# A change to a kernel

A Trainium2 kernel in Tile for eight cores. Each change is traced through the code before it is run; then its result is given, and at the end why.

## The inputs

From the reference program:

~~~python
kernel_name = 'mk_conv_attn_hybrid_d2_conv_nchw512_r2_e1adaa'
~~~

The reference program's inputs, by name, type and shape, before any split over the cores:

~~~text
x: bfloat16 [4, 256, 32, 32]
L0_conv_wk: bfloat16 [128, 256]
L0_conv_bk: bfloat16 [128]
L0_conv_wv: bfloat16 [128, 256]
L0_conv_bv: bfloat16 [128]
L0_conv_wq: bfloat16 [128, 256]
L0_conv_bq: bfloat16 [128]
L0_conv_wwg: bfloat16 [128, 128]
L0_conv_bn1_g: bfloat16 [128]
L0_conv_bn1_b: bfloat16 [128]
L0_conv_bn1_m: bfloat16 [128]
L0_conv_bn1_v: bfloat16 [128]
L0_conv_wout: bfloat16 [256, 128]
L0_conv_bout: bfloat16 [256]
L0_conv_bn2_g: bfloat16 [256]
L0_conv_bn2_b: bfloat16 [256]
L0_conv_bn2_m: bfloat16 [256]
L0_conv_bn2_v: bfloat16 [256]
L1_attn_w_qkv: bfloat16 [256, 768]
L1_attn_w_out: bfloat16 [256, 256]
L1_attn_b_out: bfloat16 [256]
L1_ffn_Wr: bfloat16 [256, 8]
L1_ffn_W1: bfloat16 [8, 256, 1024]
L1_ffn_b1: bfloat16 [8, 1024]
L1_ffn_W2: bfloat16 [8, 1024, 256]
L1_ffn_b2: bfloat16 [8, 256]
~~~

## The kernel

This version passes the check below.

~~~python
import numpy as np
import ml_dtypes
import concourse.bass as bass
from concourse import mybir
from concourse.kernels.custom_comms.operand import get_peer_info
from concourse.libnrt import PhysicalAddress, logical_to_physical_core_id
BF = mybir.dt.bfloat16
F32 = mybir.dt.float32
F32R = mybir.dt.float32r
I32 = mybir.dt.int32
I16 = mybir.dt.int16
U32 = mybir.dt.uint32
AF = mybir.ActivationFunctionType
ALU = mybir.AluOpType
AX = mybir.AxisListType
ET = mybir.EngineType
def input_shard_spec():
    return {"x": (("core_a", "core_b"), None, None, None)}
def kernel(tc, ins, outs):
    nc = tc.nc
    out = outs[0]
    mm = nc.tensor.matmul
    V_, A_, G_ = nc.vector, nc.scalar, nc.gpsimd
    cst = np.zeros((128, 532), dtype=np.float32)
    cst[:, 0:128] = np.eye(128)
    cst[:, 128:256] = np.triu(np.ones((128, 128)), 1)
    cst[:, 256:384] = np.eye(128) - 1.0 / 256.0
    cst[:, 384:512] = -1.0 / 256.0
    cst[:, 512:520] = 1.0 / 256.0
    cst[:, 520:528] = np.arange(8)[None, :]
    cst[:, 528:532] = np.kron(np.eye(4), np.ones((32, 1)))
    cst_d = nc.inline_tensor(cst.astype(ml_dtypes.bfloat16), name="cst_table")
    with (
        tc.sbuf_pool(name="cp", bufs=1) as cp,
        tc.sbuf_pool(name="wp", bufs=1) as wp,
        tc.psum_pool(name="pp", bufs=1) as psum,
        tc.manual_schedule(engines={ET.PE, ET.DVE, ET.Activation, ET.Pool}),
    ):
        names = iter(range(10 ** 6))
        def bank(b, shape=(128, 512), dtype=F32):
            return psum.tile(list(shape), dtype, name=f"b{b}_{next(names)}", offset=2048 * b)
        xf = ins["x"][0].rearrange("(g p) h w -> p g (h w)", p=128)
        xb = cp.tile([128, 2, 1024], BF, name="xb")
        cstt = cp.tile([128, 532], BF, name="cstt")
        wkvq = cp.tile([128, 3, 256], BF, name="wkvq")
        pra = cp.tile([2, 128], BF, name="pra")
        bkr = cp.tile([1, 128], BF, name="bkr")
        prb = cp.tile([16, 128], BF, name="prb")
        prc = cp.tile([80, 128], BF, name="prc")
        wout = cp.tile([128, 2, 128], BF, name="wout")
        wwg = cp.tile([128, 128], BF, name="wwg")
        wqkv = cp.tile([128, 2, 768], BF, name="wqkv")
        awo = cp.tile([128, 2, 256], BF, name="awo")
        wr = cp.tile([128, 2, 8], BF, name="wr")
        def row(k, n=1):
            return ins[k][:].rearrange("(g p) -> g p", g=n)
        nc.sync.dma_start(out=wkvq[:, 2], in_=ins["L0_conv_wq"][:, :])
        nc.scalar.dma_start(out=cstt[:, 0:128], in_=cst_d[:, 0:128])
        G_.dma_start(out=pra[1:2, :], in_=row("L0_conv_bq"))
        nc.sync.dma_start(out=xb[:, :, 0:512], in_=xf[:, :, 0:512])
        nc.scalar.dma_start(out=xb[:, :, 512:1024], in_=xf[:, :, 512:1024])
        G_.dma_start(out=wkvq[:, 1], in_=ins["L0_conv_wv"][:, :])
        nc.scalar.dma_start(out=wqkv[:], in_=ins["L1_attn_w_qkv"][:, :].rearrange("(g p) f -> p g f", p=128))
        nc.sync.dma_start(out=pra[0:1, :], in_=row("L0_conv_bv"))
        G_.dma_start(out=wkvq[:, 0], in_=ins["L0_conv_wk"][:, :])
        nc.sync.dma_start(out=bkr[:], in_=row("L0_conv_bk"))
        G_.dma_start(out=cstt[:, 128:532], in_=cst_d[:, 128:532])
        rows = {"bn1_v": (3, 1), "bn2_v": (12, 2), "bn1_g": (0, 1), "bn2_g": (6, 2), "bn1_b": (1, 1), "bn1_m": (2, 1),
                "bout": (4, 2), "bn2_b": (8, 2), "bn2_m": (10, 2)}
        for k, (r, n) in rows.items():
            eng = G_ if k in ("bn1_b", "bn1_m", "bout") else nc.sync
            eng.dma_start(out=prb[r:r + n, :], in_=row("L0_conv_" + k, n))
        nc.sync.dma_start(out=prb[14:16, :], in_=row("L1_attn_b_out", 2))
        nc.sync.dma_start(out=wout[:], in_=ins["L0_conv_wout"][:, :].rearrange("(g p) c -> p g c", p=128))
        G_.dma_start(out=wwg[:], in_=ins["L0_conv_wwg"][:, :])
        nc.sync.dma_start(out=wr[:], in_=ins["L1_ffn_Wr"][:, :].rearrange("(g p) f -> p g f", p=128))
        nc.sync.dma_start(out=prc[0:64, :], in_=ins["L1_ffn_b1"][:, :].rearrange("e (m p) -> (e m) p", p=128))
        nc.sync.dma_start(out=awo[:], in_=ins["L1_attn_w_out"][:, :].rearrange("(g p) f -> p g f", p=128))
        nc.sync.dma_start(out=prc[64:80, :], in_=ins["L1_ffn_b2"][:, :].rearrange("e (c p) -> (e c) p", p=128))
        A_.preload_act_table_set("natural_log_exp_and_others")
        ident = cstt[:, 0:128]
        tri = cstt[:, 128:256]
        cen = cstt[:, 256:384]
        neg = cstt[:, 384:512]
        inv256 = cstt[:, 512:513]
        iota8 = cstt[:, 520:528]
        heads = cstt[:, 528:532]
        iota2 = cp.tile([128, 1024], I16, name="iota2")
        G_.iota(iota2[:], [[2, 1024]], base=0, channel_multiplier=0, allow_small_or_imprecise_dtypes=True)
        hb_pool = G_.partition_id() % 2
        onesb = cp.tile([128, 128], BF, name="onesb")
        V_.memset(onesb[:], 1.0)
        xg = [cp.tile([128, 1536], BF, name=f"xg{k}") for k in range(2)]
        for k in range(2):
            V_.memset(xg[k][:, 1024:1536], 0.0)
        hb_dve = V_.partition_id() % 2
        pid_sp = nc.sync.partition_id()
        eps5 = cp.tile([128, 1], F32, name="eps5")
        V_.memset(eps5[:], 1e-5)
        ln16 = cp.tile([128, 1], F32, name="ln16")
        V_.memset(ln16[:], -float(np.log(16.0)))
        yes = [cp.tile([128, 2, 512], BF, name=f"ye{i}") for i in range(2)]
        for y_ in yes:
            V_.memset(y_[:], 0.0)
        W1 = wp.tile([128, 8, 2, 1024], BF, name="W1")
        W2 = wp.tile([128, 8, 8, 256], BF, name="W2")
        every = [[wp.tile([128, 8, 256], BF, name=f"every{c}{h}") for h in range(2)] for c in range(2)]
        tb = cp.tile([128, 2, 1024], BF, name="tb")
        tbo = cp.tile([128, 2, 512], BF, name="tbo")
        wc = cp.tile([128, 2, 768], BF, name="wc")
        wrc = cp.tile([128, 2, 2, 8], BF, name="wrc")
        prf = cp.tile([128, 96], F32, name="prf")
        bvq = cp.tile([128, 2], F32, name="bvq")
        QT = cp.tile([128, 2, 512], BF, name="QT")
        KT = cp.tile([128, 2, 1024], BF, name="KT")
        KTs = cp.tile([128, 256], BF, name="KTs")
        Vt = cp.tile([128, 8, 256], BF, name="Vt")
        OT = cp.tile([128, 2, 512], BF, name="OT")
        t2 = [cp.tile([128, 512], BF, name=f"t2{c}") for c in range(2)]
        sq2 = [cp.tile([128, 512], BF, name=f"sq2{c}") for c in range(2)]
        with (
            tc.sbuf_pool(name="s1p", bufs=1) as sp,
            tc.sbuf_pool(name="s1e", bufs=8) as ep,
            tc.sbuf_pool(name="atp", bufs=14) as ap_,
            tc.sbuf_pool(name="ato", bufs=1) as ao_,
        ):
            psw = bank(7)
            for i in range(8):
                mm(psw[:], lhsT=onesb[:], rhs=xg[0][:, 1024:1536], start=True, stop=True)
            identr = sp.tile([128, 128], F32R, name="identr")
            G_.tensor_copy(identr[:], ident)
            wT = sp.tile([128, 3, 256], BF, name="wT")
            def wtrans(i, b):
                pt = bank(b, (128, 256), BF)
                for g in range(2):
                    nc.tensor.transpose(pt[:, g * 128:(g + 1) * 128], wkvq[:, i, g * 128:(g + 1) * 128], ident)
                V_.tensor_copy(wT[:, i], pt[:])
            vr = sp.tile([128, 1024], F32R, name="vr")
            qr = sp.tile([128, 1024], F32R, name="qr")
            def proj(i, s, b):
                pq = bank(b)
                for g in range(2):
                    mm(pq[:], lhsT=wT[:, i, g * 128:(g + 1) * 128], rhs=xb[:, g, s * 512:(s + 1) * 512], start=(g == 0), stop=(g == 1))
                return pq
            wtrans(2, 6)
            psb = bank(4, (128, 2), BF)
            nc.tensor.transpose(psb[:], pra[:], ident[0:2, 0:2])
            V_.tensor_copy(bvq[:], psb[:])
            wtrans(1, 7)
            pq0 = proj(2, 0, 0)
            A_.activation(qr[:, 0:512], pq0[:], AF.Identity, bias=bvq[:, 1:2])
            pq1 = proj(2, 1, 1)
            V_.tensor_scalar(qr[:, 512:1024], pq1[:], bvq[:, 1:2], None, op0=ALU.add)
            pv0 = proj(1, 0, 2)
            A_.activation(vr[:, 0:512], pv0[:], AF.Identity, bias=bvq[:, 0:1])
            wtrans(0, 5)
            pv1 = proj(1, 1, 3)
            A_.activation(vr[:, 512:1024], pv1[:], AF.Identity, bias=bvq[:, 0:1])
            kT = sp.tile([128, 8, 128], F32, name="kT")
            Sb = [4, 0, 2]
            Es, rzs = {}, {}
            Ss = {}
            def smm(nb):
                S = Ss[nb] = bank(Sb[nb % 3], (128, 1024))
                for s in range(2):
                    sl = slice(s * 512, s * 512 + 512)
                    mm(S[:, sl], lhsT=vr[:, nb * 128:(nb + 1) * 128], rhs=qr[:, sl], start=True, stop=True)
            def sexp(nb):
                nm = ep.tile([128, 1], F32, name="nm")
                V_.tensor_reduce(nm[:], Ss[nb][:], axis=AX.X, op=ALU.max, negate=True)
                E = ap_.tile([128, 1024], BF, tag="P", name="E")
                Z = ep.tile([128, 1], F32, name="Z")
                A_.activation(E[:], Ss[nb][:], AF.Exp, bias=nm[:], accum_out=Z[:])
                Es[nb] = (E, Z)
            def norm1(nb, eng=G_):
                rz = ep.tile([128, 1], F32, name="rz")
                V_.reciprocal(rz[:], Es[nb][1][:])
                ks = ep.tile([128, 128], BF, name="ks")
                eng.tensor_scalar(ks[:], kT[:, nb], rz[:], None, op0=ALU.mult)
                rzs[nb] = ks
            pks = {}
            def kproj(hf):
                pk = pks[hf] = bank(6 + hf, (128, 4, 128))
                mm(pk[:], lhsT=onesb[0:1, :], rhs=bkr[:].unsqueeze(1).to_broadcast([1, 4, 128]), start=True, stop=False)
                for j in range(4):
                    nb = hf * 4 + j
                    for g in range(2):
                        mm(pk[:, j], lhsT=xb[:, g, nb * 128:(nb + 1) * 128], rhs=wT[:, 0, g * 128:(g + 1) * 128], start=False, stop=(j == 3 and g == 1))
            def kcopy(hf):
                A_.copy(kT[:, hf * 4:hf * 4 + 4].rearrange("p a b -> p (a b)"), pks[hf][:].rearrange("p a b -> p (a b)"))
            def av1(nb):
                for s in range(2):
                    mm(pav[s][:], lhsT=rzs[nb][:], rhs=Es[nb][0][:, s * 512:(s + 1) * 512], start=(nb == 0), stop=(nb == 7))
            sv = cp.tile([128, 3], F32, name="sv")
            s1 = cp.tile([128, 1], F32, name="s1")
            s2 = cp.tile([128, 2], F32, name="s2")
            u = cp.tile([128, 1], F32, name="u")
            ub = cp.tile([128, 1], BF, name="ub")
            wos = sp.tile([128, 2, 128], BF, name="wos")
            wosT = sp.tile([128, 256], BF, name="wosT")
            woT = sp.tile([128, 256], BF, name="woT")
            wcmb = sp.tile([128, 256], BF, name="wcmb")
            bet0 = sp.tile([128, 2], F32, name="bet0")
            beta = sp.tile([128, 2], F32, name="beta")
            def prep1a():
                pp = bank(6, (128, 16), BF)
                nc.tensor.transpose(pp[:], prb[:], ident[0:16, 0:16])
                V_.tensor_copy(prf[:, 0:16], pp[:])
                G_.tensor_copy(sv[:, 0:1], prf[:, 3:4])
                G_.tensor_copy(sv[:, 1:3], prf[:, 12:14])
            def wload():
                G_.tensor_copy(W1[:, :, 0, 0:1], prf[:, 0:8].unsqueeze(2))
                G_.tensor_copy(W2[:, :, 0, 0:1], prf[:, 0:8].unsqueeze(2))
                for e in range(8):
                    nc.sync.dma_start(out=W1[:, e], in_=ins["L1_ffn_W1"][e].rearrange("(k p) h -> p k h", p=128))
                    nc.sync.dma_start(out=W2[:, e], in_=ins["L1_ffn_W2"][e].rearrange("(m p) c -> p m c", p=128))
            def prep1b():
                A_.activation(sv[:], sv[:], AF.Ln, bias=eps5[:])
                A_.activation(sv[:], sv[:], AF.Exp, scale=-0.5)
            def prep1c():
                V_.tensor_mul(s2[:], sv[:, 1:3], prf[:, 6:8])
                V_.tensor_mul(s1[:], sv[:, 0:1], prf[:, 0:1])
            def prep1d(g):
                G_.tensor_scalar(wos[:, g], wout[:, g], s2[:, g:g + 1], None, op0=ALU.mult)
            def prep1e():
                G_.tensor_mul(u[:], prf[:, 2:3], s1[:])
                G_.tensor_sub(ub[:], prf[:, 1:2], u[:])
                G_.tensor_sub(bet0[:], prf[:, 4:6], prf[:, 10:12])
                G_.tensor_mul(bet0[:], bet0[:], s2[:])
                G_.tensor_add(bet0[:], bet0[:], prf[:, 8:10])
            def centre(g, b, o, w, pt=None, q=0):
                pt = pt or bank(b)
                for k in range(2):
                    mm(pt[:, q:q + w], lhsT=(cen if k == g else neg), rhs=wqkv[:, k, o:o + w], start=(k == 0), stop=(k == 1))
                return pt
            smm(0)
            smm(1)
            pcv = bank(7)
            for g in range(2):
                centre(g, 7, 512, 256, pcv, g * 256)
            smm(2)
            kproj(0)
            A_.copy(wc[:, :, 512:768], pcv[:].rearrange("p (g f) -> p g f", g=2))
            sexp(0)
            kcopy(0)
            kproj(1)
            sexp(1)
            kcopy(1)
            smm(3)
            norm1(0)
            sexp(2)
            prep1a()
            pav = [bank(6), bank(7)]
            smm(4)
            av1(0)
            norm1(1)
            sexp(3)
            prep1b()
            smm(5)
            av1(1)
            norm1(2)
            wload()
            sexp(4)
            prep1c()
            smm(6)
            av1(2)
            norm1(3)
            prep1d(0)
            sexp(5)
            smm(7)
            av1(3)
            norm1(4)
            prep1d(1)
            sexp(6)
            av1(4)
            norm1(5)
            prep1e()
            sexp(7)
            po = {}
            def residual(s):
                for g in range(2):
                    po[s, g] = bank(2 * s + g)
                    mm(po[s, g][:], lhsT=ident, rhs=xb[:, g, s * 512:(s + 1) * 512], start=True, stop=False)
            residual(1)
            av1(5)
            pp = bank(4, (128, 256), BF)
            for g in range(2):
                nc.tensor.transpose(pp[:, g * 128:(g + 1) * 128], wos[:, g], ident)
            norm1(6, V_)
            V_.tensor_scalar(woT[:], pp[:], s1[:], None, op0=ALU.mult)
            V_.tensor_copy(wosT[:], pp[:])
            pc = bank(5)
            mm(pc[:, 0:256], lhsT=wwg[:], rhs=woT[:], start=True, stop=True)
            for g in range(2):
                mm(pc[:, 256 + g:257 + g], lhsT=wosT[:, g * 128:(g + 1) * 128], rhs=ub[:], start=True, stop=True)
            norm1(7, V_)
            V_.tensor_copy(wcmb[:], pc[:, 0:256])
            av1(6)
            residual(0)
            av1(7)
            V_.tensor_add(beta[:], pc[:, 256:258], bet0[:])
            c0 = centre(0, 4, 0, 512)
            av = [sp.tile([128, 512], BF, name=f"av{s}") for s in range(2)]
            A_.copy(av[0][:], pav[0][:])
            V_.tensor_copy(av[1][:], pav[1][:])
            sq = sp.tile([128, 2, 1024], BF, name="sq")
            for s in range(2):
                for g in range(2):
                    mm(po[s, g][:], lhsT=wcmb[:, g * 128:(g + 1) * 128], rhs=av[s][:], start=False, stop=True)
            A_.copy(wc[:, 0, 0:512], c0[:])
            c1 = centre(1, 5, 0, 512)
            h0, h1 = slice(0, 512), slice(512, 1024)
            A_.activation(tb[:, 0, h0], po[0, 0][:], AF.Relu, bias=beta[:, 0:1])
            V_.tensor_scalar(tb[:, 1, h0], po[0, 1][:], beta[:, 1:2], 0.0, op0=ALU.add, op1=ALU.max)
            A_.activation(tb[:, 0, h1], po[1, 0][:], AF.Relu, bias=beta[:, 0:1])
            A_.activation(tb[:, 1, h1], po[1, 1][:], AF.Relu, bias=beta[:, 1:2])
            V_.tensor_mul(sq[:, :, h0], tb[:, :, h0], tb[:, :, h0])
            G_.tensor_copy(tbo[:], tb[:, :, bass.ds(hb_pool * 512, 512)])
            V_.tensor_mul(sq[:, :, h1], tb[:, :, h1], tb[:, :, h1])
            A_.copy(wc[:, 1, 0:512], c1[:])
            st = [bank(0, (128, 8)), bank(1, (128, 8))]
            rt = sp.tile([128, 8], F32, name="rt")
            rtr = sp.tile([128, 8], F32R, name="rtr")
            rtf = rtr[:].bitcast(F32)
            m2 = sp.tile([128, 8], F32, name="m2")
            def stats(i, src, s):
                for b in range(4 * s, 4 * s + 4):
                    for k in range(2):
                        mm(st[i][:, b:b + 1], lhsT=src[:, k, b * 128:(b + 1) * 128], rhs=inv256, start=(k == 0), stop=(k == 1))
            def kproj2(g, s, b):
                pk = bank(b)
                for k in range(2):
                    mm(pk[:], lhsT=wc[:, k, 256 + g * 128:256 + (g + 1) * 128], rhs=tb[:, k, s * 512:(s + 1) * 512], start=(k == 0), stop=(k == 1))
                return pk
            def qproj(g, b):
                pq = bank(b)
                for k in range(2):
                    mm(pq[:], lhsT=wc[:, k, g * 128:(g + 1) * 128], rhs=tbo[:, k], start=(k == 0), stop=(k == 1))
                return pq
            stats(0, tb, 0)
            stats(1, sq, 0)
            stats(0, tb, 1)
            stats(1, sq, 1)
            A_.activation(m2[:], st[0][:], AF.Square)
            V_.tensor_sub(rt[:], st[1][:], m2[:])
            V_.tensor_scalar(rt[:], rt[:], 0.0, None, op0=ALU.max)
            Ku = sp.tile([128, 1024], F32, name="Ku")
            Ku1 = sp.tile([128, 1024], F32, name="Ku1")
            Qu = sp.tile([128, 2, 512], F32, name="Qu")
            A_.activation(rt[:], rt[:], AF.Ln, bias=eps5[:])
            A_.activation(rtr[:], rt[:], AF.Exp, scale=-0.5)
            rt16 = cp.tile([128, 2], F32, name="rt16")
            A_.activation(rt16[:], rt[:, 0:2], AF.Exp, scale=-0.5, bias=ln16[:])
            pq0 = qproj(0, 4)
            V_.tensor_copy(Qu[:, 0], pq0[:])
            rto = sp.tile([128, 4], F32R, name="rto")
            V_.tensor_copy(rto[:], rtr[:, bass.ds(hb_dve * 4, 4)])
            pk0 = [kproj2(0, 0, 6), None]
            A_.copy(KT[:, 0, 0:256], pk0[0][:, 0:256])
            A_.copy(Ku[:, 256:512], pk0[0][:, 256:512])
            def qscale(b):
                qrep = bank(b)
                for b in range(4):
                    mm(qrep[:, b * 128:(b + 1) * 128], lhsT=rto[:, b:b + 1].to_broadcast([128, 128]), rhs=identr[:], start=True, stop=True)
                return qrep
            pk0[1] = kproj2(0, 1, 7)
            A_.copy(Ku[:, 512:1024], pk0[1][:])
            qrep = qscale(1)
            pk1 = [kproj2(1, 0, 0), None]
            A_.copy(Ku1[:, 0:512], pk1[0][:])
            V_.tensor_mul(QT[:, 0], Qu[:, 0], qrep[:])
            def krep(b):
                rep_ = bank(b, (128, 1024))
                for b in range(8):
                    mm(rep_[:, b * 128:(b + 1) * 128], lhsT=rtr[:, b:b + 1].to_broadcast([128, 128]), rhs=identr[:], start=True, stop=True)
                return rep_
            krs = []
            def k0scale():
                krs.append(krep(6))
                V_.tensor_mul(KT[:, 0, 256:1024], Ku[:, 256:1024], krs[0][:, 256:1024])
            def q1():
                pq = qproj(1, 1)
                V_.tensor_copy(Qu[:, 1], pq[:])
                V_.tensor_mul(QT[:, 1], Qu[:, 1], krs[0][:, bass.ds(hb_dve * 512, 512)])
            def prep5(b):
                pp = bank(b, (128, 80), BF)
                nc.tensor.transpose(pp[:], prc[:], ident[0:80, 0:80])
                V_.tensor_copy(prf[:, 16:96], pp[:])
            def prep6(b):
                pc = bank(b, (128, 16))
                for g in range(2):
                    for k in range(2):
                        mm(pc[:, g * 8:8 + g * 8], lhsT=(cen if k == g else neg), rhs=wr[:, k], start=(k == 0), stop=(k == 1))
                pcv = pc[:].rearrange("p (g e) -> p g e", g=2)
                V_.tensor_copy(wrc[:, :, 0], pcv)
                V_.tensor_tensor(wrc[:, :, 1], pcv, wrc[:, :, 0], op=ALU.subtract)
            def kg1(b):
                pk1[1] = kproj2(1, 1, b)
                V_.tensor_copy(Ku1[:, 512:1024], pk1[1][:])
            def k1scale():
                V_.tensor_mul(KT[:, 1], Ku1[:], krs[0][:])
                V_.tensor_mul(KTs[:], KT[:, 0, 0:256], krs[0][:, 0:256])
            def vstep(v, b):
                pv = bank(b, (128, 2, 256))
                for j in range(2):
                    for k in range(2):
                        mm(pv[:, j], lhsT=tb[:, k, (2 * v + j) * 128:(2 * v + j + 1) * 128], rhs=wc[:, k, 512:768], start=(k == 0), stop=(k == 1))
                V_.tensor_tensor(Vt[:, 2 * v:2 * v + 2], pv[:], rtf[:, 2 * v:2 * v + 2].unsqueeze(2).to_broadcast([128, 2, 256]), op=ALU.mult)
            for c in range(2):
                for h in range(2):
                    G_.memset(every[c][h][:, 1:8], 0.0)
            its = [(g, jb) for g in range(2) for jb in range(8)]
            Ps, acc = {}, {}
            slots = iter([4, 2] * 6 + [6, 4, 2] * 20)
            HALF = [slice(0, 256), slice(256, 512)]
            def scores(it):
                g, jb = it
                keys = slice(jb * 128, (jb + 1) * 128)
                S = []
                for i in range(2):
                    S.append(bank(next(slots), (128, 2, 512)))
                    for j in range(2):
                        h = 2 * i + j
                        mm(S[i][:, j], lhsT=KT[32 * h:32 * h + 32, g, keys], rhs=QT[32 * h:32 * h + 32, g], start=True, stop=True)
                    if it != its[-1]:
                        P = Ps[it, i] = ap_.tile([128, 2, 512], BF, tag="P", name="P")
                        A_.activation(P[:], S[i][:], AF.Exp, scale=(rt16[:, jb:jb + 1] if it in its[:2] else 1.0 / 16.0))
                if it == its[-1]:
                    for s in range(2):
                        P = Ps[it, s] = ap_.tile([128, 4, 256], BF, tag="P", name="P")
                        for i in range(2):
                            A_.activation(P[:, 2 * i:2 * i + 2], S[i][:, :, HALF[s]], AF.Exp, scale=1.0 / 16.0)
            def weights(it, h):
                g, jb = it
                return onesb[:, 0:32], Vt[:, jb, g * 128 + 32 * h:g * 128 + 32 * h + 32]
            def avs0(it):
                jb = it[1]
                if jb == 0:
                    acc[0] = [bank(0), bank(1)]
                for i in (0, 1):
                    for h in range(4):
                        mm(acc[0][1 - i][32 * h:32 * h + 32], lhsT=weights(it, h)[i], rhs=Ps[it, h // 2][:, h % 2], start=(jb == 0), stop=(jb == 7), tile_position=(0, 32 * h))
            def avs1(it, halves=(0, 1)):
                jb = it[1]
                if jb == 0:
                    acc[1] = [bank(b, (128, 2, 256)) for b in range(2)]
                for s in halves:
                    for i in (0, 1):
                        for h in range(4):
                            P = Ps[it, s][:, h] if it == its[-1] else Ps[it, h // 2][:, h % 2, HALF[s]]
                            mm(acc[1][s][32 * h:32 * h + 32, i], lhsT=weights(it, h)[i], rhs=P, start=(jb == 0 and i == 0), stop=(jb == 7 and i == 1), tile_position=(0, 32 * h))
            def avs(it):
                (avs0, avs1)[it[0]](it)
            rd = [ao_.tile([128, 512], F32, name=f"rd{g}") for g in range(2)]
            nu = ao_.tile([128, 512], F32, name="nu")
            dn = ao_.tile([128, 512], F32, name="dn")
            LIMIT = 60.0
            bnd = ao_.tile([128, 2, 2], F32, name="bnd")
            bprod = ao_.tile([128, 2], F32, name="bprod")
            bprb = ao_.tile([128, 2], BF, name="bprb")
            bmax = ao_.tile([1, 1], F32, name="bmax")
            flag = ao_.tile([1, 1], I32, name="flag")
            def bound_a():
                G_.tensor_copy(KT[:, 0, 0:256], KTs[:])
                for i, t, n in ((0, QT, 512), (1, KT, 1024)):
                    src, w = sq[:, :, 0:n], n
                    V_.tensor_scalar(src.bitcast(I16), t[:].bitcast(I16), 0x7FFF, None, op0=ALU.bitwise_and)
                    while w > 128:
                        w //= 2
                        V_.tensor_max(src[:, :, 0:w], src[:, :, 0:w], src[:, :, w:2 * w])
                    V_.tensor_reduce(bnd[:, i], src[:, :, 0:w], axis=AX.X, op=ALU.max)
                V_.tensor_mul(bprod[:], bnd[:, 0], bnd[:, 1])
                V_.tensor_copy(bprb[:], bprod[:])
            def bound_b():
                pb = bank(next(slots), (1, 8))
                for g in range(2):
                    mm(pb[:, 4 * g:4 * g + 4], lhsT=bprb[:, g:g + 1], rhs=heads, start=True, stop=True)
                V_.tensor_reduce(bmax[:], pb[:], axis=AX.X, op=ALU.max)
                V_.tensor_scalar(flag[:], bmax[:], 16.0 * LIMIT, None, op0=ALU.is_gt)
            def norm_g0():
                V_.tensor_copy(dn[:], acc[0][1][:])
                V_.tensor_copy(nu[:], acc[0][0][:])
                bound_b()
                V_.reciprocal(rd[0][:], dn[:])
                V_.tensor_mul(OT[:, 0], nu[:], rd[0][:])
            def exact_attention():
                QTf = QT[:].rearrange("p g n -> p (g n)")
                KTf = KT[:].rearrange("p g n -> p (g n)")
                OTf = OT[:].rearrange("p g n -> p (g n)")
                with tc.For_i(0, 8, 1) as it:
                    g = it // 4
                    po_ = po2b[0][0][:, 0:128]
                    xq = ao_.tile([128, 128], BF, name="xq")
                    xk = ap_.tile([128, 1024], BF, tag="P", name="xk")
                    xv = ap_.tile([128, 8, 128], BF, tag="P", name="xv")
                    V_.tensor_copy(xq[:], QTf[:, bass.ds(it * 128, 128)])
                    V_.tensor_copy(xk[:], KTf[:, bass.ds(g * 1024, 1024)])
                    V_.tensor_copy(xv[:], Vt[:, :, bass.ds(g * 128, 128)])
                    for h in range(4):
                        hp = slice(32 * h, 32 * h + 32)
                        S = bank(6, (128, 1024))
                        for s in range(2):
                            mm(S[:, s * 512:(s + 1) * 512], lhsT=xq[hp, :], rhs=xk[hp, s * 512:(s + 1) * 512], start=True, stop=True)
                        nm = ao_.tile([128, 1], F32, name="xnm")
                        V_.tensor_reduce(nm[:], S[:], axis=AX.X, op=ALU.max, negate=True)
                        V_.tensor_scalar(nm[:], nm[:], 1.0 / 16.0, None, op0=ALU.mult)
                        E = ap_.tile([128, 1024], BF, tag="P", name="xE")
                        Z = ao_.tile([128, 1], F32, name="xZ")
                        A_.activation(E[:], S[:], AF.Exp, scale=1.0 / 16.0, bias=nm[:], accum_out=Z[:])
                        V_.reciprocal(Z[:], Z[:])
                        V_.tensor_scalar(E[:], E[:], Z[:], None, op0=ALU.mult)
                        pt = po2b[1][0][:].bitcast(BF).rearrange("p (a b) -> p a b", a=8)
                        for j in range(8):
                            nc.tensor.transpose(pt[:, j], E[:, j * 128:(j + 1) * 128], ident)
                        EtT = ap_.tile([128, 8, 128], BF, tag="P", name="xT")
                        V_.tensor_copy(EtT[:], pt)
                        for j in range(8):
                            mm(po_[hp], lhsT=xv[:, j, 32 * h:32 * h + 32], rhs=EtT[:, j], start=(j == 0), stop=(j == 7), tile_position=(0, 32 * h))
                    V_.tensor_copy(OTf[:, bass.ds(it * 128, 128)], po_)
            scores(its[0])
            k0scale()
            vstep(0, 0)
            scores(its[1])
            vstep(1, 1)
            scores(its[2])
            vstep(2, 0)
            vstep(3, 1)
            scores(its[3])
            kg1(0)
            q1()
            scores(its[4])
            k1scale()
            pend = its[:5]
            def drain(n):
                while len(pend) > n:
                    p = pend.pop(0)
                    avs(p)
                    if p == (0, 7):
                        norm_g0()
            for i, it in enumerate(its[5:], 5):
                drain(max(4 - max(i - 5, 0), 2 if i < 13 else 1))
                scores(it)
                pend.append(it)
                if i == 6:
                    b = next(slots)
                    prep5(b)
                    prep6(b + 1)
                    bound_a()
            drain(2)
            _, (fl,) = nc.values_load_multi_w_load_instructions(
                flag[0:1, :], engines=[ET.PE, ET.Activation, ET.DVE, ET.Pool, ET.SP], min_val=0, max_val=1, skip_runtime_bounds_check_because="a comparison gives 0 or 1")
            b0, b1 = next(slots), next(slots)
            po2b = [[bank(b + c) for c in range(2)] for b in (b0, b1)]
            po2 = [[t[:, 0:256] for t in row_] for row_ in po2b]
            def outproj_a():
                for s in range(2):
                    sl = slice(s * 256, s * 256 + 256)
                    for c in range(2):
                        mm(po2[s][c], lhsT=ident, rhs=tbo[:, c, sl], start=True, stop=False)
                        mm(po2[s][c], lhsT=awo[:, 0, c * 128:(c + 1) * 128], rhs=OT[:, 0, sl], start=False, stop=False)
            def outproj_b(s):
                sl = slice(s * 256, s * 256 + 256)
                for c in range(2):
                    mm(po2[s][c], lhsT=awo[:, 1, c * 128:(c + 1) * 128], rhs=OT[:, 1, sl], start=False, stop=True)
            def tokens2(s):
                sl = HALF[s]
                A_.activation(t2[0][:, sl], po2[s][0], AF.Identity, bias=prf[:, 14:15])
                V_.tensor_scalar(t2[1][:, sl], po2[s][1], prf[:, 15:16], None, op0=ALU.add)
            def squares2(s, eng=V_):
                sl = HALF[s]
                A_.activation(sq2[0][:, sl], t2[0][:, sl], AF.Square)
                eng.tensor_mul(sq2[1][:, sl], t2[1][:, sl], t2[1][:, sl])
            with tc.If(fl) as cmp:
                avs(its[-2])
                avs(its[-1])
                exact_attention()
                outproj_a()
                for s in range(2):
                    outproj_b(s)
                    tokens2(s)
                squares2(0)
            with cmp.Else():
                avs(its[-2])
                outproj_a()
                avs1(its[-1], (0,))
                avs1(its[-1], (1,))
                for s in range(2):
                    sl = HALF[s]
                    A_.activation(rd[1][:, sl], acc[1][s][:, 0], AF.Ln)
                    A_.activation(rd[1][:, sl], rd[1][:, sl], AF.Exp, scale=-1.0)
                    V_.tensor_mul(OT[:, 1, sl], acc[1][s][:, 1], rd[1][:, sl])
                    outproj_b(s)
                tokens2(0)
                squares2(0)
                tokens2(1)
        with tc.sbuf_pool(name="qp", bufs=1) as qp, tc.sbuf_pool(name="l2p", bufs=1) as lp:
            z2t = [qp.tile([128, 256], BF, name=f"z2t{c}") for c in range(4)]
            Pd = [qp.tile([128, 1024], BF, name=f"Pd{c}") for c in range(4)]
            yT = qp.tile([128, 2, 1536], BF, name="yT")
            G = [qp.tile([128, 2, 512], BF, name=f"G{i}") for i in range(4)]
            regs = qp.tile([128, 16], I32, name="regs")
            regsd = qp.tile([128, 16], I32, name="regsd")
            if True:
                def warm(t, n, w=512):
                    for _ in range(n):
                        mm(t[:, 0:w], lhsT=onesb[:], rhs=xg[0][:, 1024:1024 + w], start=True, stop=True)
                dummy = bank(2)
                pls = [bank(6 + i, (128, 2, 8)) for i in range(2)]
                stm = bank(0, (128, 4))
                stq = bank(1, (128, 4))
                ptr = bank(4, (128, 3, 256), BF)
                mx = lp.tile([128, 4, 8], F32, name="mx")
                ix = lp.tile([128, 4, 8], U32, name="ix")
                def stat2(st_, src):
                    for c in range(4):
                        for k in range(2):
                            mm(st_[:, c:c + 1], lhsT=src[k][:, c * 128:(c + 1) * 128], rhs=inv256, start=(k == 0), stop=(k == 1))
                for c in range(4):
                    n = 0
                    for k in range(2):
                        for hl in range(2):
                            mm(pls[c // 2][:, c % 2], lhsT=t2[k][:, c * 128:(c + 1) * 128], rhs=wrc[:, k, hl], start=(n == 0), stop=(n == 3))
                            n += 1
                stat2(stm, t2)
                for i in range(2):
                    for j in range(2):
                        V_.max(mx[:, 2 * i + j], pls[i][:, j])
                    for j in range(2):
                        V_.max_index(ix[:, 2 * i + j], mx[:, 2 * i + j], pls[i][:, j])
                squares2(1, G_)
                ptrs = [bank(7, (128, 256), BF)[:]] + [ptr[:, c] for c in range(3)]
                def token_major(c):
                    for k in range(2):
                        nc.tensor.transpose(ptrs[c][:, k * 128:(k + 1) * 128], t2[k][:, c * 128:(c + 1) * 128], ident)
                for c in range(1, 4):
                    token_major(c)
                stat2(stq, sq2)
                og = lp.tile([128, 2, 2, 4, 8], BF, name="og")
                ogs = lp.tile([128, 2, 4, 8], BF, name="ogs")
                i8 = iota8.unsqueeze(1).unsqueeze(1).to_broadcast([128, 2, 4, 8])
                ix2 = ix[:, :, 0:2].rearrange("p c i -> p i c").unsqueeze(3).to_broadcast([128, 2, 4, 8])
                V_.tensor_tensor(og[:, 0], i8, ix2, op=ALU.is_equal)
                V_.tensor_tensor(og[:, 1], i8, ix2, op=ALU.is_gt)
                V_.tensor_add(ogs[:], og[:, :, 0], og[:, :, 1])
                sel, lts = ogs[:, 0], ogs[:, 1]
                pr = bank(5, (128, 4, 8))
                for c in range(4):
                    mm(pr[:], lhsT=onesb[:], rhs=lts[:, c:c + 1].to_broadcast([128, 4, 8]), start=(c == 0), stop=False)
                for c in range(3):
                    mm(pr[:, c + 1:4], lhsT=onesb[:], rhs=sel[:, c:c + 1].to_broadcast([128, 3 - c, 8]), start=False, stop=False)
                mm(pr[:], lhsT=tri, rhs=sel[:], start=False, stop=True)
                pc = bank(6, (128, 2, 8))
                for i, src in ((0, sel), (1, lts)):
                    for c in range(4):
                        mm(pc[:, i], lhsT=onesb[:], rhs=src[:, c], start=(c == 0), stop=(c == 3))
                token_major(0)
                warm(dummy, 4)
                rs = lp.tile([128, 4], F32, name="rs")
                ed = lp.tile([128, 4], F32, name="ed")
                A_.activation(rs[:], stm[:], AF.Square)
                vq = lp.tile([128, 4], F32, name="vq")
                A_.copy(vq[:], stq[:])
                G_.tensor_sub(rs[:], vq[:], rs[:])
                G_.tensor_scalar(rs[:], rs[:], 0.0, None, op0=ALU.max)
                A_.activation(rs[:], rs[:], AF.Ln, bias=eps5[:])
                A_.activation(rs[:], rs[:], AF.Exp, scale=-0.5)
                nb_ = lp.tile([128, 4], F32, name="nb")
                pp = lp.tile([128, 2, 4, 8], F32, name="pp")
                psd = lp.tile([128, 2, 4], F32, name="psd")
                p2 = lp.tile([128, 2, 4], F32, name="p2")
                pab = lp.tile([128, 4], F32, name="pab")
                V_.scalar_tensor_tensor(pp[:], in0=og[:, 0], scalar=2.0, in1=pr[:].unsqueeze(1).to_broadcast([128, 2, 4, 8]), op0=ALU.mult, op1=ALU.mult)
                V_.tensor_reduce(p2[:], pp[:], axis=AX.X, op=ALU.add)
                V_.tensor_add(psd[:, 0], p2[:, 0], p2[:, 1])
                V_.tensor_sub(psd[:, 1], p2[:, 0], p2[:, 1])
                Pa = [None] + [lp.tile([128, 1024], I16, name=f"Pa{c}") for c in range(1, 3)]
                Pb = lp.tile([128, 2, 1024], BF, name="Pb")
                def z2(c):
                    A_.activation(z2t[c][:], ptrs[c], AF.Identity, scale=rs[:, c:c + 1], bias=nb_[:, c:c + 1])
                def slot_abs(c, sl=slice(0, 1024)):
                    A_.activation(Pa[c][:, sl], iota2[:, sl], AF.Abs, scale=-2.0, bias=psd[:, 0, c:c + 1])
                def slot_eq(c, sl=slice(0, 1024)):
                    V_.tensor_scalar(Pd[c][:, sl], Pa[c][:, sl], pab[:, c:c + 1], None, op0=ALU.is_equal)
                h0, h1 = slice(0, 512), slice(512, 1024)
                Pg = [lp.tile([128, 1024], BF, name=f"Pg{c}") for c in range(4)]
                G_.tensor_scalar(Pg[1][:], iota2[:], p2[:, 1, 3:4], None, op0=ALU.is_equal)
                slot_abs(1, h0)
                V_.tensor_scalar(Pb[:, 0], iota2[:], p2[:, 0, 0:1], None, op0=ALU.is_equal)
                V_.scalar_tensor_tensor(nb_[:], in0=stm[:], scalar=-1.0, in1=rs[:], op0=ALU.mult, op1=ALU.mult)
                V_.scalar_tensor_tensor(pab[:], in0=psd[:, 1], scalar=-1.0, in1=psd[:, 1], op0=ALU.mult, op1=ALU.max)
                V_.tensor_scalar(Pb[:, 1], iota2[:], p2[:, 1, 0:1], None, op0=ALU.is_equal)
                slot_eq(1, h0)
                z2(1)
                slot_abs(1, h1)
                slot_abs(2)
                z2(2)
                z2(3)
                px = [bank(i) for i in range(4)]
                V_.tensor_scalar(z2t[0][:], ptrs[0], rs[:, 0:1], nb_[:, 0:1], op0=ALU.mult, op1=ALU.add)
                V_.tensor_scalar(Pg[0][:], iota2[:], p2[:, 0, 3:4], None, op0=ALU.is_equal)
                slot_eq(1, h1)
                V_.tensor_add(Pd[0][:], Pb[:, 0], Pb[:, 1])
                V_.tensor_sub(ed[:], mx[:, :, 1], mx[:, :, 0])
                V_.tensor_scalar(regs[:, 0:8], pc[:, 0], 1.0, None, op0=ALU.max)
                V_.tensor_copy(regs[:, 8:16], pc[:, 1])
                V_.tensor_mul(ed[:], ed[:], rs[:])
                slot_eq(2)
                V_.tensor_copy(regsd[:], regs[:])
                V_.tensor_add(Pd[3][:], Pg[0][:], Pg[1][:])
                A_.activation(ed[:], ed[:], AF.Exp)
                gwarm = lp.tile([128, 4], F32, name="gwarm")
                A_.activation(gwarm[:], ed[:], AF.Gelu)
                def disp(c):
                    for i in range(4):
                        mm(px[i][:], lhsT=z2t[c][:, (i % 2) * 128:(i % 2) * 128 + 128], rhs=Pd[c][:, (i // 2) * 512:(i // 2) * 512 + 512], start=(c == 1), stop=(c == 3))
                for c in (1, 0, 2, 3):
                    disp(c)
                def pgate(c):
                    Pg0 = lp.tile([128, 1024], BF, name="Pg_a")
                    Pg1 = lp.tile([128, 1024], BF, name="Pg_b")
                    yield lambda: V_.tensor_scalar(Pg0[:], iota2[:], p2[:, 0, c:c + 1], g01[:, 0, c:c + 1], op0=ALU.is_equal, op1=ALU.mult)
                    yield lambda: V_.tensor_scalar(Pg1[:], iota2[:], p2[:, 1, c:c + 1], g01[:, 1, c:c + 1], op0=ALU.is_equal, op1=ALU.mult)
                    yield lambda: V_.tensor_add(Pg[c][:], Pg0[:], Pg1[:])
                pieces = [f for c in range(4) for f in pgate(c)]
                NOCHK = "counts and prefix sums of 1024 routed pairs lie in 0..1024"
                _, vald = nc.values_load_multi_w_load_instructions(
                    regsd[0:1, :], engines=[ET.DVE], min_val=0, max_val=1024, skip_runtime_bounds_check_because=NOCHK)
                for s in range(2):
                    A_.copy(xg[0][:, s * 512:(s + 1) * 512], px[2 * s][:])
                    V_.tensor_copy(xg[1][:, s * 512:(s + 1) * 512], px[2 * s + 1][:])
                g01 = lp.tile([128, 2, 4], F32, name="g01")
                V_.tensor_scalar(g01[:, 0], ed[:], 1.0, None, op0=ALU.add)
                V_.reciprocal(g01[:, 0], g01[:, 0])
                V_.tensor_mul(g01[:, 1], ed[:], g01[:, 0])
            _, vals = nc.values_load_multi_w_load_instructions(
                regs[0:1, :], engines=[ET.PE, ET.Activation, ET.Pool], min_val=0, max_val=1024, skip_runtime_bounds_check_because=NOCHK)
            yS = [lp.tile([128, 2, 256], BF, name=f"yS{i}") for i in range(4)]
            with (
                tc.sbuf_pool(name="fp", bufs=2) as fp,
            ):
                srs, xes, hs = {}, {}, {}
                hbank = iter([4, 5, 6, 7] * 40)
                def setup(e):
                    srs[e] = {}
                    for nm_, eng, vv in (("pe", nc.tensor, vals), ("act", nc.scalar, vals), ("dve", nc.vector, vald)):
                        r = eng.shape_register(e)
                        eng.move_shape([r], [[(1, vv[e]), (1, 1), (1, 1), (1, 1)]])
                        srs[e][nm_] = r
                    hs[e] = [fp.tile([128, 512], BF, name=f"h{m}") for m in range(8)]
                def xload(e):
                    xes[e] = fp.tile([128, 2, 512], BF, name="xe", bufs=3)
                    for k in range(2):
                        V_.tensor_copy(xes[e][:, k], xg[k][:, bass.ds(vald[8 + e], 512)])
                def w1(e, m):
                    pe, act = srs[e]["pe"], srs[e]["act"]
                    ph = bank(next(hbank))
                    for k in range(2):
                        mm(ph[:].shape_from_register(pe), lhsT=W1[:, e, k, m * 128:(m + 1) * 128],
                           rhs=(xg[k][:, 0:512] if e == 0 else xes[e][:, k]).shape_from_register(pe), start=(k == 0), stop=(k == 1))
                    A_.activation(hs[e][m][:].shape_from_register(act), ph[:].shape_from_register(act), AF.Gelu, bias=prf[:, 16 + e * 8 + m:17 + e * 8 + m])
                pys = {}
                fills = {(6, 0): 0, (6, 4): 1, (7, 0): 2, (7, 4): 3}
                def w2(e, m):
                    pe, dv, act = (srs[e][k] for k in ("pe", "dve", "act"))
                    if m == 0:
                        pys[e] = [bank(2 * (e % 2) + c) for c in range(2)]
                    for c in range(2):
                        mm(pys[e][c][:].shape_from_register(pe), lhsT=W2[:, e, m, c * 128:(c + 1) * 128],
                           rhs=hs[e][m][:].shape_from_register(pe), start=(m == 0), stop=(m == 7))
                    if m == 7:
                        for c in range(2):
                            bias = prf[:, 80 + 2 * e + c:81 + 2 * e + c]
                            if e == 7 and c == 0:
                                A_.activation(yes[e % 2][:, c].shape_from_register(act), pys[e][c][:].shape_from_register(act), AF.Identity, bias=bias)
                            else:
                                V_.tensor_scalar(yes[e % 2][:, c].shape_from_register(dv), pys[e][c][:].shape_from_register(dv), bias, None, op0=ALU.add)
                        eng, vv = (G_, vals) if e < 6 else (V_, vald)
                        eng.tensor_copy(yT[:, :, bass.ds(vv[8 + e], 512)], yes[e % 2][:])
                def gfill(i):
                    pg = bank(next(hbank), (128, 2, 512), BF)
                    for j in range(2):
                        for c in range(4):
                            nc.tensor.transpose(pg[:, j, c * 128:(c + 1) * 128], Pg[c][:, (2 * i + j) * 128:(2 * i + j + 1) * 128], ident)
                    V_.tensor_copy(G[i][:], pg[:])
                LAG = 4
                setup(0)
                for i in range(64 + LAG):
                    e, m = divmod(i, 8)
                    if i < 64:
                        w1(e, m)
                        if m == 2:
                            for n in ((1, 2) if e == 0 else (e + 2,)):
                                if n < 8:
                                    xload(n)
                        if m == 4 and e < 7:
                            setup(e + 1)
                    if i >= LAG:
                        w2(*divmod(i - LAG, 8))
                    if i >= 8 and m in (1, 3, 6) and pieces:
                        pieces.pop(0)()
                    if (e, m) in fills:
                        gfill(fills[e, m])
                for i in range(4):
                    pt = bank(next(hbank), (128, 2, 256), BF)
                    for j in range(2):
                        for c in range(2):
                            nc.tensor.transpose(pt[:, j, c * 128:(c + 1) * 128], yT[:, c, (2 * i + j) * 128:(2 * i + j + 1) * 128], ident)
                    if i % 2 == 0:
                        A_.copy(yS[i][:], pt[:])
                    else:
                        V_.tensor_copy(yS[i][:], pt[:])
                for h in range(2):
                    hs_ = slice(h * 256, h * 256 + 256)
                    for c in range(2):
                        pf = bank(c + 2 * h, (128, 256))
                        for i in range(8):
                            mm(pf[:], lhsT=yS[i // 2][:, i % 2, c * 128:(c + 1) * 128], rhs=G[i // 2][:, i % 2, hs_], start=(i == 0), stop=(i == 7))
                        V_.tensor_add(every[c][h][:, 0], pf[:], t2[c][:, hs_])
            ov = out[:, :, :, :].rearrange("b (g p) (s q h) w -> g q p b s (h w)", p=128, s=2, q=2)
            pieces = [(c, h) for h in range(2) for c in range(2)]
            theirs = [every[c][h][:, 1:8] for c, h in pieces]
            with tc.collective(replica_groups=[list(range(8))], shared_outs=theirs, sems=4) as cc:
                for arm in tc.SwitchCoreId([ET.Pool], n=128):
                    r = arm.logical % 8
                    base_core = arm.logical - r
                    def route(a, b):
                        return get_peer_info(PhysicalAddress.from_phys(logical_to_physical_core_id(a)), PhysicalAddress.from_phys(logical_to_physical_core_id(b)))
                    if r == 0:
                        cc.wait_entry_barrier(synchronizes=theirs)
                    for k, (c, h) in enumerate(pieces):
                        if r:
                            info = route(arm.logical, base_core)
                            cc.remote_dma(every[c][h][:, r], every[c][h][:, 0], remote_sem=cc.sems[k],
                                          pid=info.peer_pid, routing_id=info.peer_routing_id, dma_engine_mask=info.peer_dma_mask)
                        else:
                            tot = sum(bin(route(base_core + j, base_core).peer_dma_mask).count("1") for j in range(1, 8))
                            cc.wait_inc(cc.sems[k], tot, acquire=[every[c][h][:, 1:8]])
            for core in tc.Switch({ET.SP: pid_sp}, 8):
                if core == 0:
                    for k, (c, h) in enumerate(pieces):
                        for i in range(2):
                            nc.sync.dma_start(out=ov[c, h][:, :, i], in_=every[c][h][:].rearrange("p (b s) f -> p b s f", s=2)[:, :, i])
~~~

## The check

Each version is built for the chip and then run in the instruction-level simulator with its race detector on. The run must end, and the outputs must be finite and agree with the reference within bounds. A version can fail by a data race, a semaphore race, a deadlock, NaN or inf, wrong values, a read of memory that it has not written, or a refusal by the build. The simulator fills memory that was never written with NaN and refuses most reads of bytes that still belong to an earlier tile. Tile gives a tile its slot at its first write; tiles of one tag take their slots in the order in which the code first writes them, while other ready work may be reordered; a deadlock over slots is found when the kernel is built.

## Change 1, to the kernel above

~~~diff
--- before.py
+++ after.py
@@ -759,7 +759,7 @@
                            rhs=(xg[k][:, 0:512] if e == 0 else xes[e][:, k]).shape_from_register(pe), start=(k == 0), stop=(k == 1))
                     A_.activation(hs[e][m][:].shape_from_register(act), ph[:].shape_from_register(act), AF.Gelu, bias=prf[:, 16 + e * 8 + m:17 + e * 8 + m])
                 pys = {}
-                fills = {(6, 0): 0, (6, 4): 1, (7, 0): 2, (7, 4): 3}
+                fills = {(5, 2): 0, (5, 6): 1, (6, 2): 2, (6, 6): 3}
                 def w2(e, m):
                     pe, dv, act = (srs[e][k] for k in ("pe", "dve", "act"))
                     if m == 0:
@@ -770,10 +770,14 @@
                     if m == 7:
                         for c in range(2):
                             bias = prf[:, 80 + 2 * e + c:81 + 2 * e + c]
-                            if e == 7 and c == 0:
-                                A_.activation(yes[e % 2][:, c].shape_from_register(act), pys[e][c][:].shape_from_register(act), AF.Identity, bias=bias)
+                            if e < 7:
+                                V_.tensor_scalar(yes[e % 2][:, c].shape_from_register(dv), pys[e][c][:].shape_from_register(dv), bias, None, op0=ALU.add)
+                            elif c:
+                                V_.tensor_scalar(yT[:, c, bass.ds(vald[15], 512)], pys[e][c][:], bias, None, op0=ALU.add)
                             else:
-                                V_.tensor_scalar(yes[e % 2][:, c].shape_from_register(dv), pys[e][c][:].shape_from_register(dv), bias, None, op0=ALU.add)
+                                A_.activation(yT[:, c, bass.ds(vals[15], 512)], pys[e][c][:], AF.Identity, bias=bias)
+                        if e == 7:
+                            return
                         eng, vv = (G_, vals) if e < 6 else (V_, vald)
                         eng.tensor_copy(yT[:, :, bass.ds(vv[8 + e], 512)], yes[e % 2][:])
                 def gfill(i):
@@ -782,6 +786,15 @@
                         for c in range(4):
                             nc.tensor.transpose(pg[:, j, c * 128:(c + 1) * 128], Pg[c][:, (2 * i + j) * 128:(2 * i + j + 1) * 128], ident)
                     V_.tensor_copy(G[i][:], pg[:])
+                def slot_major(i):
+                    pt = bank(next(hbank), (128, 2, 256), BF)
+                    for j in range(2):
+                        for c in range(2):
+                            nc.tensor.transpose(pt[:, j, c * 128:(c + 1) * 128], yT[:, c, (2 * i + j) * 128:(2 * i + j + 1) * 128], ident)
+                    if i % 2 == 0:
+                        A_.copy(yS[i][:], pt[:])
+                    else:
+                        V_.tensor_copy(yS[i][:], pt[:])
                 LAG = 4
                 setup(0)
                 for i in range(64 + LAG):
@@ -798,17 +811,12 @@
                         w2(*divmod(i - LAG, 8))
                     if i >= 8 and m in (1, 3, 6) and pieces:
                         pieces.pop(0)()
+                    if i in (65, 66):
+                        slot_major(i - 65)
                     if (e, m) in fills:
                         gfill(fills[e, m])
-                for i in range(4):
-                    pt = bank(next(hbank), (128, 2, 256), BF)
-                    for j in range(2):
-                        for c in range(2):
-                            nc.tensor.transpose(pt[:, j, c * 128:(c + 1) * 128], yT[:, c, (2 * i + j) * 128:(2 * i + j + 1) * 128], ident)
-                    if i % 2 == 0:
-                        A_.copy(yS[i][:], pt[:])
-                    else:
-                        V_.tensor_copy(yS[i][:], pt[:])
+                slot_major(2)
+                slot_major(3)
                 for h in range(2):
                     hs_ = slice(h * 256, h * 256 + 256)
                     for c in range(2):
~~~

### Trace

Step 1. The hunks in order.
- `fills` moves the four `gfill` calls from (6,0), (6,4), (7,0), (7,4) to (5,2), (5,6), (6,2), (6,6). It touches `hbank` banks 4 to 7, `Pg` and `G`.
- `w2` with m == 7: for e < 7 DVE does both halves into `yes`. For e == 7 the results go straight into `yT[:, c, bass.ds(...[15], 512)]` from `pys[e][c][:]`, c = 0 on ScalarE with `vals[15]` and c = 1 on DVE with `vald[15]`, followed by `return`. It touches `yT`, PSUM banks 2 and 3, and drops `yes[1]` for expert 7.
- `slot_major(i)` is the old tail loop body as a function: `hbank`, `yT`, `yS`.
- In the main loop `slot_major(0)` and `slot_major(1)` run at i = 65 and 66; 2 and 3 run after the loop.

Step 2. Are the gate matrices complete before the earlier `gfill`? Twelve pieces pop under `i >= 8 and m in (1, 3, 6)`: i = 9, 11, 14, 17, 19, 22, 25, 27, 30, 33, 35, 38. The first `gfill` is now at i = 42, the next at 46, 50 and 54. The last `V_.tensor_add(Pg[c][:], ...)` is emitted at i = 38, so each transpose of `Pg` follows its writer in the code and Tile puts the semaphore between DVE and PE. `pieces.pop(0)()` at i = 38 closes the question.

Step 3. Bank rotation. `hbank` yields 4, 5, 6, 7 in turn. Tile (128, 2, 512) in bf16 is 2048 bytes, one bank. `w1` takes 64 draws, `gfill` 4, `slot_major` 4: 72 of 160, as before. At i = 42, `w1(5,2)` is draw 42 counting from 0, and bank 4 + 42 % 4 = 6; `gfill(0)` then takes 7. Bank 7's former tile is the `ph` of i = 41, whose Gelu is already emitted and does not depend on anything later. At i = 65, draws 0 to 67 are spent, so `slot_major(0)` takes bank 4 and `slot_major(1)` bank 5; their former tiles are the `ph` of i = 60 and 61, whose Gelu reads are emitted. The former holders' readers all stand earlier on their queues, so no cycle forms.

Step 4. Do `slot_major(0)` and `slot_major(1)` read `yT` too early? At i = 65 the call `w2(*divmod(61, 8))` is `w2(7, 5)`, and at i = 66 it is `w2(7, 6)`; expert 7's write comes at i = 67. The two calls read columns 0 to 255 and 256 to 511. Could expert 7 own a column below 512? Its start is `vald[15]`, loaded from `regsd[:, 8:16]`, a copy of `regs[:, 8:16]`, the sum of `lts`, which counts pairs whose expert is below 7. Each of 512 tokens selects two different experts, so expert 7 receives at most 512 of 1024 pairs, and its start is at least 512. Columns below 512 are final after `w2(6, 7)` at i = 59.

Step 5. Are those columns written at all? Expert 0 starts at 0 and each of experts 0 to 6 copies 512 columns from `yes`, which is zeroed by `V_.memset(y_[:], 0.0)`. Starts ascend and no count exceeds 512, so experts 0 to 6 cover every column below expert 7's start. The later yT writes wait on the transposes through Tile's access history, since the tensor is the same and the range is dynamic. This suspicion fails.

Step 6. Bounds and registers of the new write. `vals` is loaded for PE, Activation and Pool; `vald` for DVE. Both names fit their engines. Maximum start 1024 plus 512 is 1536, the width of `yT`. ScalarE writes c = 0 and DVE writes c = 1, different bytes, and they read banks 2 and 3, so the two engines do not share a bank. ScalarE and VectorE both read PSUM and write SBUF legally.

Step 7. Which bytes of the PSUM tiles does expert 7 read? The old lines read `pys[e][c][:].shape_from_register(...)`, that is count7 columns. The new ones read `pys[e][c][:]`, all 512 fp32 columns. Who wrote them? The writer is `mm(pys[e][c][:].shape_from_register(pe), ..., start=(m == 0), stop=(m == 7))`, with the register set by `eng.move_shape([r], [[(1, vv[e]), ...]])` to count7. For 1024 pairs over 8 experts the mean count is 128; only a count of exactly 512, every token selecting expert 7, would fill the tile. Taking 128 as a sample value, columns 0 to 127 are written and columns 128 to 511 of each bank are not written by this tile.

Step 8. What lies in columns count7 to 511? `pys[7]` are fresh tiles, `bank(2 * (e % 2) + c)`, banks 2 and 3. Earlier tiles there are `px[2]` and `px[3]`, whose `disp` wrote all 512 columns, and then `pys[1]`, `pys[3]` and `pys[5]`, each a separate tile that wrote only its own count. So the tail holds finite data of earlier tiles. Per the Trainium skill's PSUM page, a `first_mm` matmul clears only the written bits of the bank, not the data, so nothing rewrites that tail for the new tile.

Step 9. Would the values matter? Expert 7's start plus count7 is 1024, so the tail lands in `yT` columns from 1024 on, which no `slot_major` reads: `slot_major(3)` ends at 1024. A count of zero is raised to 1 by `ALU.max` and then lands at 1024, likewise unread. Numerically the tail is harmless, so wrong values and NaN do not follow from it.

Step 10. Does the check itself object? The stated rule is that the simulator refuses most reads of bytes that still belong to an earlier tile. Columns count7 to 511 of banks 2 and 3 belong to `pys[5]`, `pys[3]`, `pys[1]` or `px` at that moment, and the two expert-7 instructions name them in full. Whether ownership is passed by a tile's slot grant or by bytes actually written is not visible in the kernel; the wording "bytes that still belong" favours bytes written. The `yes` path avoided this by shaping the PSUM read and zeroing the SBUF buffer first.

Step 11. Remaining places. `yS` is created before the `fp` pool, and `slot_major` writes each index once. `pf` banks 2 and 3 follow `pys[7]` as ordinary releases. The moved `G` copies precede their `pf` readers. For e < 7 the `yes` path still uses DVE for both halves, as it did. Nothing there fails.

Step 12. Weighing. Order, bounds, coverage and banks hold. The one fault is the full-width read of `pys[7][c]` where only count7 columns were written by that tile, met at `w2(7, 7)` on every schedule unless expert 7 has all 512 tokens. The forecast is a refused read of another tile's leftover PSUM bytes; the doubt is how the simulator assigns ownership under a register-shaped write.

Verdict before the run: it reads memory that it has not written, or goes out of bounds (chance of passing: 24 in 100).

### Result

The version read memory that it had not written, or went out of bounds.

~~~text
concourse.bass_interp.WorkerFailure: Worker process crashed during simulation: 1 (exit code 1), 2 (exit code 1), 3 (exit code 1), 4 (exit code 1), 5 (exit code 1), 6 (exit code 1), 7 (exit code 1), 8 (exit code 1)
Worker 1 raised RuntimeError: Attempt to read data for psum tensor b2_184_2089 (id: 185) accessed memory that's potentially conflicting with
- b2_103_1366 (line 41, id: 104)
- b2_161_1936 (line 41, id: 162)
~~~

## Trying a fix

Step 7 found this fault. `b2_184` is `pys[7][0]`, read in full by ScalarE; counting `bank` calls, `b2_161` is `pys[5][0]` and `b2_103` is `px[2]`, which still own columns past expert 7's count. `pys[7][1]`, in bank 3, has the same fault.

~~~diff
--- before.py
+++ after.py
@@ -765,7 +765,10 @@
                     if m == 0:
                         pys[e] = [bank(2 * (e % 2) + c) for c in range(2)]
+                        if e == 7:
+                            for c in range(2):
+                                mm(pys[e][c][:], lhsT=onesb[:], rhs=xg[0][:, 1024:1536], start=True, stop=False)
                     for c in range(2):
                         mm(pys[e][c][:].shape_from_register(pe), lhsT=W2[:, e, m, c * 128:(c + 1) * 128],
-                           rhs=hs[e][m][:].shape_from_register(pe), start=(m == 0), stop=(m == 7))
+                                   rhs=hs[e][m][:].shape_from_register(pe), start=(m == 0 and e < 7), stop=(m == 7))
                     if m == 7:
                         for c in range(2):
~~~

Two matmuls of zeros from `xg[0][:, 1024:1536]` write all 512 columns of both tiles, and the shaped matmuls then add without a second start. The tail becomes the bias, in unread `yT` columns from 1024. `kproj` already opens a tile in full and adds to parts. The remaining risk is the new ScalarE write at `vals[15]`, which no run has yet passed. Chance of passing: 88 in 100.

The patched version passed the check.

The run confirms that filling both expert-7 tiles satisfies the check; the patched version was not run on a chip. The patch cures the stale read: columns past the count now hold zeros before the bias. It keeps both direct writes into `yT` and the moved `gfill` and `slot_major` calls, and adds two full-width matmuls. No hunk was tested alone.

## Why change 1 failed

The deciding rule comes from the stated check: most reads of bytes that still belong to an earlier tile are refused. Before the change, `pys[e][c][:].shape_from_register(act)` and its `(dv)` twin held the read to the columns that the matmuls had written, and the copy into `yT` came from `yes`, zeroed at the start.

By the code only the checker objects: the stale tail lands in `yT` from column 1024, which no `slot_major` reads. Not run on a chip.

The trace in hindsight. The forecast was right, by the right cause. Step 7 decided it, setting the count-wide matmul write against the 512-column read; step 8 named the earlier owners.

Step 3 is false in one place: "Bank 7's former tile is the `ph` of i = 41". `gfill(0)` is draw 43, and the previous bank 7 draw is 39, the `ph` of i = 39; i = 41 took bank 5. Its conclusion stands, since that Gelu is emitted earlier still.

Step 10 leaned towards ownership by bytes written rather than by slot grant. The result bears that out, since a tile as old as `px[2]` is still named, and the patched version passes once all 512 columns are written. No second fault showed.

To carry over. When a change drops `shape_from_register` from a PSUM read while the matmuls into that tile keep it, compare the two widths: unless another write to the same tile covers them, columns outside the written count still belong to earlier tiles of that bank, and the simulator refuses the read even if no later consumer uses them.
